# A change to a kernel

A Trainium2 kernel in raw Bass for eight cores. Each change is traced through the code before it is run; then its result is given, and at the end why.

## The inputs

From the reference program:

~~~python
kernel_name = 'mk_prb_d1_jaxref_r8_a3f553'
~~~

The reference program's inputs, by name, type and shape, before any split over the cores:

~~~text
L0_attn_hidden_states: float32 [2, 2048, 128]
L0_attn_Wqkv: float32 [128, 384]
L0_attn_bqkv: float32 [384]
L0_attn_Wout: float32 [128, 128]
L0_attn_bout: float32 [128]
L0_ffn_Wqkv: float32 [6, 128, 3072]
L0_ffn_q_scale: float32 [6, 64]
L0_ffn_k_scale: float32 [6, 64]
L0_ffn_Wo: float32 [6, 1024, 128]
L0_ffn_ln_g: float32 [6, 128]
L0_ffn_ln_b: float32 [6, 128]
L0_ffn_W1: float32 [6, 128, 682]
L0_ffn_b1: float32 [6, 682]
L0_ffn_W2: float32 [6, 341, 128]
L0_ffn_b2: float32 [6, 128]
~~~

## The kernel

This version passes the check below. Parts that the changes do not touch are left out, as marked.

~~~python
import math
from collections import namedtuple
from contextlib import ExitStack
import numpy as np
import concourse.bass as bass
from concourse import mybir
P = 128
BATCH, SEQ, D = 2, 2048, 128
DEPTH, HEADS, DH = 6, 16, 64
INNER = HEADS * DH
WIN = 32
WINS = P // WIN
HALF = DH // 2
QK_SCALE = 8.0
FF = int(D * 4 * 2 / 3)
FK = 3
FROWS = [P, P, FF - 2 * P]
NH, NDH, NM = 16, 8, 64
NL = SEQ // NM
PINV_ITERS = 6
PAIRS = NH // 2
EPS = 1e-5
CORES = 8
PER_BATCH = CORES // BATCH
REACH = 2 + WIN
SLAB_TILES = 5
SLAB = SLAB_TILES * P
HALO_TILES = 1
LOCAL = HALO_TILES + SLAB_TILES
OWN = -(-(SEQ - SLAB) // (PER_BATCH - 1))
assert OWN + REACH * (DEPTH - 1) <= SLAB
ENDS = [min(SLAB + i * OWN, SEQ) for i in range(PER_BATCH)]
# ... lines 33 to 36 left out
UH = HEADS // 2
# ... lines 38 to 44 left out
C_IDENT = C_ROT + 4 * LOCAL * DH
# ... lines 46 to 53 left out
TILES = [(layer, t) for layer in range(DEPTH) for t in range(0 if layer == 0 else HALO_TILES, LOCAL)]
FIRST = [TILES.index((layer, 0 if layer == 0 else HALO_TILES)) for layer in range(DEPTH)]
N_TILES = len(TILES)
N_UNITS = 2 * N_TILES
LAST_LAG = 8
# ... lines 59 to 62 left out
def constants(core):
    first = core % PER_BATCH == 0
    start = ENDS[core % PER_BATCH] - SLAB - HALO_TILES * P
    half = np.arange(0, DH, 2, dtype=np.float32)
# ... lines 67 to 92 left out
def after(eng, sem, n):
    if n >= 0:
        eng.wait_ge(sem, n + 1)
def run_steps(step, n_units, lag, unit, lead=0):
    for s in range(-lead, n_units + lag):
        step(lambda k: unit(s - k) if 0 <= s - k < n_units else None)
def attention_unit(g):
    n = g // 2
    return Unit(g, g % 2, n, n % 2, *TILES[n])
def plain_unit(g):
    return Unit(g, 0, g, g % 2, 0, g)
def final_unit(layer):
    return 2 * (FIRST[layer + 1] if layer + 1 < DEPTH else N_TILES) - 1 if layer >= 0 else -1
def program(nc, hid, slab, a_wqkv, a_bqkv, a_wout, a_bout, wqkv, q_scale, k_scale, wo, ln_g, ln_b, w1, b1, w2, b2,
# ... lines 107 to 109 left out
    ALU, ACT, AX = mybir.AluOpType, mybir.ActivationFunctionType, mybir.AxisListType
    ctx = ExitStack()
    with ctx:
        def sb(name, shape, dt=fp32, scope=ctx):
            return scope.enter_context(nc.sbuf_tensor(name, shape, dt))
        def sem(name):
            return ctx.enter_context(nc.semaphore(name))
        psum = ctx.enter_context(nc.psum_tensor("psum", [P, 8 * 512], fp32))
        bank = [psum[:, i * 512:(i + 1) * 512] for i in range(8)]
        xa = sb("xa", [P, LOCAL * P + 1])
        att = sb("att", [P, SLAB_TILES, D])
        consts = sb("consts", [P, C_MASK])
        rot = consts[:, C_ROT:C_IDENT].rearrange("p (k t d) -> p k t d", k=4, t=LOCAL)
        ident = consts[:, C_IDENT:C_IDENT + P]
        decay = consts[:, C_DECAY:C_DECAY + 1]
        earlier = consts[:, C_EARLIER:C_EARLIER + 1]
# ... lines 126 to 130 left out
        x_in, c_in, m_in, p_in, s_init = sem("x_in"), sem("c_in"), sem("m_in"), sem("p_in"), sem("s_init")
        s_stat, s_ln, s_norm, s_tr, s_put, f_par = (sem(n) for n in ("s_stat", "s_ln", "s_norm", "s_tr", "s_put", "f_par"))
        def rows(h):
            return slice(64 * h, 64 * h + 64)
# ... lines 135 to 157 stand in the diff
                last = nc.gpsimd.tensor_tensor(
                    tab[:, layer % 2, k, :, dst], rot[:, k, :, src * HALF:(src + 1) * HALF],
                    scales[:, k // 2, layer:layer + 1, dst].broadcast_to([P, LOCAL, HALF]), ALU.mult)
# ... lines 161 to 167 stand in the diff
            xq = sb("xq", [P, SLAB], scope=ny)
            xl = sb("xl", [P, NM], scope=ny)
            a_land, a_in = sem("a_land"), sem("a_in")
            aw = sb("aw", [P, 3 * D], scope=ny)
# ... lines 172 to 186 left out
            with ExitStack() as scope:
# ... lines 188 to 192 left out
                GROUPS = [(4 * i, 4) for i in range(CHUNKS)] + [(BT, 4), (BT + 4, LOCAL - 4)]
                BATCHES = [(0, 8), (8, LN_TILES)]
                STATS = 7
                x_first, x_zero, s_newton = sem("x_first"), sem("x_zero"), sem("s_newton")
                with nc.Block() as block:
                    @block.sync
                    def _(sp):
# ... lines 200 to 232 left out
                    def _(pool):
                        nc.gpsimd.memset(xa[64:P, 0:1], 0.0).then_inc(x_zero, 1)
                        pool.wait_ge(x_zero, 1)
                        nc.gpsimd.memset(par[:, :, :], 0.0).then_inc(f_par, 1)
                        for n in range(CHUNKS):
                            after(pool, a_kT, n)
                            c = slice(n * CHUNK, (n + 1) * CHUNK)
                            nc.gpsimd.tensor_tensor(kT_lo[:, c], kT[:, n % 2, :], kT_hi[:, c], ALU.subtract).then_inc(a_klo, 1)
                        pool.wait_ge(a_in, 64)
                        pool.wait_ge(s_init, 3)
                        nc.gpsimd.tensor_tensor(att[:, :, :], att[:, :, :], about[:, :].unsqueeze(1).broadcast_to([P, SLAB_TILES, D]),
                                                ALU.add).then_inc(a_bias, 1)
                    @block.vector
                    def _(dve):
                        mean, var, diff, r, sq = (small[:, k, :] for k in (0, 1, 2, 4, 5))
                        def moments(n):
                            first, end = BATCHES[n]
# ... lines 250 to 263 left out
                        def normalise(n):
                            first, end = BATCHES[n]
# ... lines 266 to 312 left out
                    def _(act):
# ... lines 314 to 320 left out
                        def put(n):
                            first, count = GROUPS[n]
# ... lines 323 to 334 left out
                        def step(at):
                            u = at(0)
                            if u:
                                after(act, a_k_mm, u.g)
                                after(act, a_klo, u.g - 2)
                                nc.scalar.activation(kT[:, u.slot, :], bank[2 + u.slot][:, :], ACT.Identity, bias=ab[:, 1:2])
                                nc.scalar.activation(kT_hi[:, u.n * CHUNK:(u.n + 1) * CHUNK], bank[2 + u.slot][:, :], ACT.Identity,
                                                     bias=ab[:, 1:2]).then_inc(a_kT, 1)
                                after(act, a_v_mm, u.g)
                                after(act, a_vtr, u.g - 2)
                                nc.scalar.activation(vTc[:, u.slot, :], bank[4 + u.slot][:, :], ACT.Identity,
                                                     bias=ab[:, 2:3]).then_inc(a_vT, 1)
                            u = at(1)
                            if u:
                                after(act, a_vtr, u.g)
                                nc.scalar.copy(vt[:, u.n * 4:u.n * 4 + 4, :], bank[6 + u.slot][:, :].rearrange("p (a c) -> p a c", a=4))\
                                    .then_inc(a_v, 1)
# ... lines 352 to 360 left out
                    def _(pe):
                        pe.wait_ge(c_in, 16)
                        def step(at):
                            u = at(0)
                            if u:
                                x = xb[:, u.n * CHUNK:(u.n + 1) * CHUNK]
                                after(pe, s_put, u.n)
                                after(pe, a_kT, u.g - 2)
                                nc.tensor.matmul(bank[2 + u.slot][:, :], aw[:, D:2 * D], x, start=True, stop=True).then_inc(a_k_mm, 1)
                                after(pe, a_vT, u.g - 2)
                                nc.tensor.matmul(bank[4 + u.slot][:, :], aw[:, 2 * D:3 * D], x, start=True, stop=True).then_inc(a_v_mm, 1)
                            u = at(1)
                            if u:
                                after(pe, a_vT, u.g)
                                after(pe, a_v, u.g - 2)
                                for j in range(4):
                                    last = nc.tensor.transpose(bank[6 + u.slot][:, j * P:(j + 1) * P], vTc[:, u.slot, j * P:(j + 1) * P], ident)
                                last.then_inc(a_vtr, 1)
# ... lines 379 to 403 left out
            with ExitStack() as inner:
# ... lines 405 to 411 left out
                pick = sb("pick", [P, 2, 2 * NDH], scope=inner)
                b_s, b_half, b_max, b_e, b_sum, b_rs, b_z, b_tr, b_u, b_zT, b_ztr, b_pick = (
                    sem(n) for n in ("b_s", "b_half", "b_max", "b_e", "b_sum", "b_rs", "b_z", "b_tr", "b_u", "b_zT", "b_ztr", "b_pick"))
                b_pT_act, b_pT_dve = sem("b_pT_act"), sem("b_pT_dve")
                with nc.Block() as block:
                    @block.gpsimd
                    def _(pool):
                        for k, v in enumerate((7.0, 15.0, 13.0)):
                            for h in range(2):
                                last = nc.gpsimd.tensor_scalar(idc[rows(h), k, :], ident[rows(h), rows(h)], v, None, ALU.mult)
                        last.then_inc(c_x, 1)
                    @block.vector
                    def _(dve):
# ... lines 425 to 430 stand in the diff
                            dve.wait_ge(c_x, 1)
                            dve.wait_ge(c_s, 1)
                            nc.vector.tensor_reduce(m2[:, :], s2, AX.X, ALU.max).then_inc(c_x, 1)
# ... lines 434 to 436 left out
                        def landmarks_norm():
                            dve.wait_ge(c_x, 4)
                            nc.vector.tensor_reduce(d2[:, :], e2[:, :, :], AX.X, ALU.add).then_inc(c_x, 1)
# ... lines 440 to 444 left out
                        def step(at):
# ... lines 446 to 486 left out
                    def _(act):
                        def step(at):
# ... lines 489 to 508 left out
                    def _(pe):
# ... lines 510 to 540 left out
                        def step(at):
# ... lines 542 to 574 left out
                        run_steps(step, PAIRS, 2, plain_unit)
            with ExitStack() as inner:
                x2T, viT, kvT, ti = (sb(n, [P, GR, PER, NM], scope=inner) for n in ("x2T", "viT", "kvT", "ti"))
# ... lines 578 to 584 stand in the diff
                    def product(out_bank, left_T, right, g):
                        for j in range(PER):
                            for h in range(2):
                                last = nc.tensor.matmul(out_bank[rows(h), j * NM:(j + 1) * NM], left_T[rows(h), g, j, :],
# ... lines 589 to 591 left out
                    def _(pe):
# ... lines 593 to 598 left out
                        for it in range(PINV_ITERS):
# ... lines 600 to 612 left out
                            for g in range(GR):
                                after(pe, i_t3, n + g)
                                product(bank[2 * g + 1], ti, v, g).then_inc(i_vn, 1)
# ... lines 616 to 620 left out
                        last.then_inc(y_mm_a, 1)
                    @block.sync
                    def _(sp):
                        for i in range(STAGES, PIECES):
# ... lines 625 to 631 stand in the diff
                            nc.gpsimd.tensor_copy(wqkv_hi[:, 0, c], stage[:, i % STAGES, :]).then_inc(w_high, 1)
                            pool.wait_ge(w_high, i + 1)
                            nc.gpsimd.tensor_tensor(wqkv_lo[:, 0, c], stage[:, i % STAGES, :], wqkv_hi[:, 0, c], ALU.subtract).then_inc(w_low, 1)
# ... lines 635 to 640 stand in the diff
                            n = GR * it
                            for k, (ready, done) in enumerate(((i_kv, i_t1), (i_a, i_t2), (i_b, i_t3))):
                                for g in range(GR):
                                    after(dve, ready, n + g)
                                    if k == 0:
                                        after(dve, i_vn, n + g - GR)
# ... lines 647 to 654 stand in the diff
                            after(act, c_xT, g)
                            nc.scalar.copy(x2T[:, g, :, :], lane(2 * g)).then_inc(i_v, 1)
                        for it in range(PINV_ITERS):
                            n = GR * it
                            for g in range(GR):
                                after(act, i_kvt, n + g)
                                nc.scalar.copy(kvT[:, g, :, :], lane(2 * g + 1)).then_inc(i_kvT, 1)
                            for g in range(GR):
                                after(act, i_vn, n + g)
                                nc.scalar.mul(viT[:, g, :, :], lane(2 * g + 1), 0.25).then_inc(i_v, 1)
        with ExitStack() as scope:
            def buf(name, shape, dt=fp32):
                return sb(name, shape, dt, scope)
# ... lines 668 to 672 left out
            rc, rs = (buf(n, [P, 2, 2, UH, 2, HALF]) for n in ("rc", "rs"))
# ... lines 674 to 682 left out
            oT = buf("oT", [P, 2, 2, 4, P])
            stats, mv, ve = buf("stats", [P, 2, 6]), buf("mv", [P, 2, 2]), buf("ve", [P, 2, 1])
            lv, v0, v1, vr = (buf(n, [P, 2, 1]) for n in ("lv", "v0", "v1", "vr"))
            xn = buf("xn", [P, P])
            xnT = buf("xnT", [P, P])
# ... lines 688 to 700 stand in the diff
            q_sq, k_sq, v_raw = sem("q_sq"), sem("k_sq"), sem("v_raw")
            ss_sum, ss_ready, ln_done, r0_ready = (sem(n) for n in ("ss_sum", "ss_ready", "ln_done", "r0_ready"))
            nt_sq, nt_half, r_ready = sem("nt_sq"), sem("nt_half"), sem("r_ready")
            q_used, k_used, rot_q, rot_k = sem("q_used"), sem("k_used"), sem("rot_q"), sem("rot_k")
            qn_ready, kn_ready, qT_mm, kT_mm = sem("qn_ready"), sem("kn_ready"), sem("qT_mm"), sem("kT_mm")
            qb_ready, halo_ready, kb_ready = sem("qb_ready"), sem("halo_ready"), sem("kb_ready")
            s_mm, max_done, sub_done, e_ready = (sem(n) for n in ("s_mm", "max_done", "sub_done", "e_ready"))
            den_done, rden_ready, p_ready = sem("den_done"), sem("rden_ready"), sem("p_ready")
            pT_mm, pT_ready, av_mm, oT_ready = (sem(n) for n in ("pT_mm", "pT_ready", "av_mm", "oT_ready"))
            y_mm, y_used = sem("y_mm"), sem("y_used")
            v2_ready = [sem("v2_ready0"), sem("v2_ready1")]
            v2_tail = sem("v2_tail")
            f1_mm, f1_stat, f1_mv, f1_ve, f1_ln, f1_r0, f1_nt, f1_r = (
                sem(n) for n in ("f1_mm", "f1_stat", "f1_mv", "f1_ve", "f1_ln", "f1_r0", "f1_nt", "f1_r"))
            f2_norm, f2_tr, f2_xT = (sem(n) for n in ("f2_norm", "f2_tr", "f2_xT"))
            f2_gate, f2_val, f2_gelu, f2_h, f2_y, f2_halo, f2_res = (
                sem(n) for n in ("f2_gate", "f2_val", "f2_gelu", "f2_h", "f2_y", "f2_halo", "f2_res"))
            bA, bT, bS, bX, bO, bY, bF = bank[0:2], bank[2], bank[3], bank[4], bank[5], bank[6], bank[7]
            s1 = psum[:, 0:NH * NM].rearrange("p (h m) -> p h m", m=NM)
            def before(n):
                return TILES.index((TILES[n][0] - 1, TILES[n][1]))
            def pieces_done(layer):
                return PIECES * (layer + 1)
            def tile(u):
                return u if u and u.half == 1 else None
            def first_half(u):
                return u if u and u.half == 0 else None
# ... lines 728 to 741 stand in the diff
                                s = u.g - 2 * FIRST[layer - 1]
                                for i in range(PIECES):
                                    if max(0, 2 * FIRST[layer - 1] + i - 2) == u.g:
                                        load_wqkv(sp, layer, i)
                                if s == 9:
# ... lines 747 to 757 stand in the diff
                            after(sp, v_raw, u.g)
# ... lines 759 to 762 left out
                            for x in range(2):
                                tok, by_win = vtok[:, u.slot, x, :, :, :], v2[x * 64:x * 64 + 2 * WIN, u.slot, :, :, :, :]
                                sp.dma_start(by_win[WIN:2 * WIN, 0, :, :, :], tok[0:WIN, :, :, :]).then_inc(v2_ready[u.slot], 16)
# ... lines 766 to 772 stand in the diff
                    nc.gpsimd.memset(kb[:, :, :, P:P + WIN], 0.0).then_inc(init, 1)
                    def q_normal(u):
# ... lines 775 to 777 left out
                        nc.gpsimd.tensor_tensor(qkn[:, 0, :, :], rc[:, u.half, 0, :, :, :].rearrange("p h f d -> p h (f d)"),
                                                r[:, u.half, 0:UH].unsqueeze(2).broadcast_to([P, UH, DH]), ALU.mult).then_inc(qn_ready, 1)
# ... lines 780 to 813 left out
                    def p_normal(u):
                        after(pool, rden_ready, u.g)
                        nc.gpsimd.tensor_tensor(e[:, u.half, :, :], e[:, u.half, :, :],
                                                rden[:, u.half, :].unsqueeze(2).broadcast_to([P, UH, 2 * WIN]),
                                                ALU.mult).then_inc(p_ready, 1)
                    def own_normal(t):
# ... lines 820 to 826 stand in the diff
                        run(low_and_tables, at(0))
# ... lines 828 to 835 stand in the diff
                        after(act, f2_gate, u.n)
                        after(act, f2_h, u.n - 1)
                        for k in range(FK):
                            last = nc.scalar.activation(ge[0:FROWS[k], k, :], bX[0:FROWS[k], k * P:(k + 1) * P], ACT.Gelu,
# ... lines 840 to 913 left out
                    def v_copy(u):
# ... lines 915 to 917 left out
                            act.wait_ge(v2_ready[u.slot], V2_TILE * (u.n // 2))
# ... lines 919 to 936 stand in the diff
                        run(q_square, at(0))
                        run(exponent, at(2))
                        run(k_square, at(0))
                        run(x_high, first_half(at(-1)))
                        run(q_copy, at(1))
                        run(xn_copy, tile(at(7)))
                        run(p_copy, at(3))
                        run(k_copy, at(1))
                        run(ffn_root, tile(at(6)))
# ... lines 946 to 955 stand in the diff
                    def add_to_stream(source, t, done, scalar, op0):
                        for h in range(2):
                            dst = xa[rows(h), t * P + h:(t + 1) * P + h]
# ... lines 959 to 962 left out
                    nc.vector.tensor_tensor(par_halo[:, :], par[:, 0, B_B2:B_B2 + 1], earlier, ALU.mult).then_inc(f2_halo, 1)
# ... lines 964 to 1009 left out
                    def ffn_add(v):
# ... lines 1011 to 1013 left out
                        if v.n < HALO_TILES:
                            add_to_stream(y2, v.t, f2_halo, earlier, ALU.mult)
                            dve.wait_ge(f2_halo, 2)
                            for h in range(2):
                                dst = xa[rows(h), v.t * P + h:(v.t + 1) * P + h]
# ... lines 1019 to 1034 left out
                    def attention_add(u):
# ... lines 1036 to 1038 left out
                        else:
                            for h in range(2):
                                dst = xa[rows(h), u.t * P + h:(u.t + 1) * P + h]
# ... lines 1042 to 1053 left out
                    def newton(u, f):
# ... lines 1055 to 1063 left out
                        if u:
                            after(dve, nt_sq, u.g)
                            nc.vector.scalar_tensor_tensor(out=r1[:, :], in0=r1[:, :], scalar=-0.5 * R_SCALE ** 2,
                                                           in1=ss[:, h, :], op0=ALU.mult, op1=ALU.mult).then_inc(nt_half, 1)
                        if f:
                            after(dve, f1_nt, 2 * f.n)
                            nc.vector.scalar_tensor_tensor(out=v1[:, i, :], in0=v1[:, i, :], scalar=-0.5, in1=ve[:, i, :], op0=ALU.mult,
                                                           op1=ALU.mult).then_inc(f1_nt, 1)
                        if u:
# ... lines 1073 to 1075 left out
                            nc.vector.scalar_tensor_tensor(out=r[:, h, :], in0=r1[:, :], scalar=1.5, in1=r0[:, h, :],
                                                           op0=ALU.add, op1=ALU.mult).then_inc(r_ready, 1)
                        if f:
# ... lines 1079 to 1091 stand in the diff
                            .then_inc(d_sub, 1)
                    def own_denominators(t):
# ... lines 1094 to 1103 stand in the diff
                        run(ffn_aggregate, tile(at(6)))
                        run(subtract, at(2))
                        run(ffn_normal, tile(at(7)))
                        run(ffn_variance, tile(at(6)))
                        run(ffn_add, tile(at(8)))
                        run(q_rotate, at(0))
                        run(squares, at(0))
                        run(denominators, at(2))
                        run(attention_add, tile(at(5)))
                        run(reciprocals, at(2))
# ... lines 1114 to 1123 stand in the diff
                        c, lb = slice(first + u.half * UW, first + (u.half + 1) * UW), u.layer % 2
# ... lines 1125 to 1134 left out
                    def k_turn(u):
                        after(pe, kn_ready, u.g)
                        after(pe, qb_ready, u.g)
                        for c in range(UP):
                            last = nc.tensor.transpose(bT[:, c * P:(c + 1) * P], qkn[:, 1, 2 * c:2 * c + 2, :].rearrange("p a d -> p (a d)"), ident)
                        last.then_inc(kT_mm, 1)
                    def v_project(u):
# ... lines 1142 to 1148 stand in the diff
                    def scores(u):
# ... lines 1150 to 1153 left out
                        for c in range(UP):
                            for w in range(WINS):
                                i = ((c // 2 * 2 + w // 2) * 2 + c % 2) * 2 * WIN
                                for a in range(2):
                                    at_row = (w % 2 * 2 + a) * WIN
                                    last = nc.tensor.matmul(
                                        bS[at_row:at_row + WIN, i:i + 2 * WIN], qb[rows(a), c, w * WIN:(w + 1) * WIN],
# ... lines 1161 to 1167 stand in the diff
                    def x_turn(u):
                        after(pe, y_used, u.n)
                        after(pe, f2_xT, u.n - 1)
                        nc.tensor.transpose(bF[:, 0:P], xa[:, u.t * P:(u.t + 1) * P], ident).then_inc(f1_mm, 1)
# ... lines 1172 to 1177 left out
                    def q_project(u):
                        if u.half == 0:
                            pe.wait_ge(w_low, pieces_done(u.layer))
                            after(pe, xs_low, u.n)
# ... lines 1182 to 1196 stand in the diff
                            after(pe, f2_gelu, (u.g - 5) // 2)
                        for i in range(4):
                            last = nc.tensor.transpose(bX[:, i * P:(i + 1) * P], e[:, u.half, 2 * i:2 * i + 2, :].rearrange("p a d -> p (a d)"), ident)
                        last.then_inc(pT_mm, 1)
                    def xn_turn(u):
                        after(pe, f2_norm, u.n)
                        nc.tensor.transpose(bF[:, P:2 * P], xn[:, :], ident).then_inc(f2_tr, 1)
                    def q_turn(u):
                        after(pe, qn_ready, u.g)
                        after(pe, kb_ready, u.g - 1)
                        for c in range(UP):
# ... lines 1208 to 1213 stand in the diff
                        pe.wait_ge(v2_tail, V2_TAIL * (u.n + 1))
# ... lines 1215 to 1218 left out
                        for a in range(2):
                            for w in range(WINS):
                                for h in range(2):
                                    last = nc.tensor.matmul(
                                        by_pair[rows(h), a, :, w, :], v2[:, u.slot, w, u.half, a * 2 + h, :],
# ... lines 1224 to 1239 stand in the diff
                        after(pe, d_sub, t - 1)
                        for c in range(2):
# ... lines 1242 to 1254 stand in the diff
                            last = nc.tensor.transpose(psum[:, 2 * 512 + c * P:2 * 512 + (c + 1) * P],
# ... lines 1256 to 1267 stand in the diff
                        run(scores, at(2))
                        run(value, tile(at(8)))
                        run(x_turn, tile(at(6)))
                        run(k_project, at(0))
                        run(q_project, at(0))
                        run(ffn_out, tile(at(8)))
                        run(p_turn, at(3))
                        run(xn_turn, tile(at(7)))
# ... lines 1276 to 1307 stand in the diff
    import concourse.bacc as bacc
# ... lines 1309 to 1315 left out
shared["L0_ffn_Wo"].reshape(DEPTH, HEADS // 2, P, D).transpose(0, 2, 1, 3))
    in_maps = []
    for core in range(CORES):
        batch, end = x[core // PER_BATCH], ENDS[core % PER_BATCH]
        start = end - SLAB - HALO_TILES * P
        before = np.zeros((max(-start, 0), D), x.dtype)
# ... lines 1322 to 1330 left out
    for core in range(CORES):
        i = core % PER_BATCH
        own = ENDS[i] - (ENDS[i - 1] if i else 0)
        parts.append(r.results[core]["out_x"][SLAB - own:])
    return np.concatenate(parts).reshape(BATCH, SEQ, D)
~~~

## The check

Each version is built for the chip and then run in the instruction-level simulator with its race detector on. The run must end, and the outputs must be finite and agree with the reference within bounds. A version can fail by a data race, a semaphore race, a deadlock, NaN or inf, wrong values, a read of memory that it has not written, or a refusal by the build. The simulator fills memory that was never written with NaN and refuses most reads of bytes that still belong to an earlier tile.

## Change 1, to the kernel above

~~~diff
--- before.py
+++ after.py
@@ -135,23 +135,23 @@
         stage = sb("stage", [P, STAGES, PIECE])
         wqkv_hi, wqkv_lo = sb("wqkv_hi", [P, 2, 3 * INNER], part), sb("wqkv_lo", [P, 2, 3 * INNER], part)
         w1_sb = sb("w1_sb", [P, 2, 2 * FF])
-        w2_sb = sb("w2_sb", [P, FK, D])
-        wo_sb = sb("wo_sb", [P, HEADS // 2, D])
+        w2_sb = sb("w2_sb", [P, 2, FK, D])
+        wo_sb = sb("wo_sb", [P, 2, HEADS // 2, D])
         tab = sb("tab", [P, 2, 4, LOCAL, DH])
         w_in = [sem(f"w_in{k}") for k in range(STAGES)]
-        wo_in, w1_in, w2_in = sem("wo_in"), sem("w1_in"), sem("w2_in")
+        wo_in, w1_in, w2_in = ([sem(f"{n}{k}") for k in range(2)] for n in ("wo_in", "w1_in", "w2_in"))
         w_high, w_low, f_tab = (sem(n) for n in ("w_high", "w_low", "f_tab"))
         def load_wqkv(sp, layer, i):
             k = (PIECES * layer + i) % STAGES
             after(sp, w_low, PIECES * layer + i - STAGES)
             sp.dma_start(stage[:, k, :], wqkv[layer, :, i * PIECE:(i + 1) * PIECE]).then_inc(w_in[k], 16)
         def load_wo(sp, layer):
-            sp.dma_start(wo_sb[:, :, :], wo[layer, :, :, :]).then_inc(wo_in, 16)
+            sp.dma_start(wo_sb[:, layer % 2, :, :], wo[layer, :, :, :]).then_inc(wo_in[layer % 2], 16)
         def load_w1(sp, layer):
-            sp.dma_start(w1_sb[:, layer % 2, :], w1[layer, :, :]).then_inc(w1_in, 16)
+            sp.dma_start(w1_sb[:, layer % 2, :], w1[layer, :, :]).then_inc(w1_in[layer % 2], 16)
         def load_w2(sp, layer):
-            sp.dma_start(w2_sb[:, 0:2, :], w2[layer, 0:2 * P, :].rearrange("(c p) n -> p c n", p=P)).then_inc(w2_in, 16)
-            sp.dma_start(w2_sb[0:FROWS[2], 2, :], w2[layer, 2 * P:FF, :]).then_inc(w2_in, 16)
+            sp.dma_start(w2_sb[:, layer % 2, 0:2, :], w2[layer, 0:2 * P, :].rearrange("(c p) n -> p c n", p=P)).then_inc(w2_in[layer % 2], 16)
+            sp.dma_start(w2_sb[0:FROWS[2], layer % 2, 2, :], w2[layer, 2 * P:FF, :]).then_inc(w2_in[layer % 2], 16)
         def make_table(layer, k):
             for hf in range(2):
                 dst, src = slice(hf * HALF, (hf + 1) * HALF), (hf + k) % 2
@@ -161,7 +161,10 @@
             last.then_inc(f_tab, 1)
         qTa = sb("qTa", [P, SLAB])
         klb = sb("klb", [P, NH, NM])
-        yp = sb("yp", [P, PAIRS, P + 2 * NDH])
+        yb, yT = sb("yb", [P, P]), sb("yT", [P, P])
+        yw = sb("yw", [P, PAIRS, D])
+        parity = sb("parity", [P, 2])
+        wout2 = sb("wout2", [P, 2, D])
         awout = sb("awout", [P, D])
         with ExitStack() as ny:
             xb = sb("xb", [P, SEQ], scope=ny)
@@ -425,6 +428,8 @@
                         s2 = bank[7][:, 0:PAIRS * NM].rearrange("p (n m) -> p n m", m=NM)
                         nc.vector.tensor_reduce(pick[:, :, :], ident.rearrange("p (g a c) -> p a c g", g=4, a=2), AX.X, ALU.add)\
                             .then_inc(b_pick, 1)
+                        dve.wait_ge(b_pick, 1)
+                        nc.vector.tensor_reduce(parity[:, :], pick[:, :, :], AX.X, ALU.add)
                         nc.vector.tensor_tensor(klb[:, :, :], kl[:, :].unsqueeze(1).broadcast_to([P, NH, NM]),
                                                 consts[:, C_HEAD:C_HEAD + NH].unsqueeze(2).broadcast_to([P, NH, NM]), ALU.mult)
                         def landmarks_max():
@@ -578,7 +583,7 @@
                 c_xT = sem("c_xT")
                 i_v, i_kv, i_kvt, i_kvT, i_t1, i_a, i_t2, i_b, i_t3, i_vn = (
                     sem(n) for n in ("i_v", "i_kv", "i_kvt", "i_kvT", "i_t1", "i_a", "i_t2", "i_b", "i_t3", "i_vn"))
-                y_mm_a, y_zero = sem("y_mm_a"), sem("y_zero")
+                y_mm_a = sem("y_mm_a")
                 with nc.Block() as block:
                     def lane(b):
                         return bank[b][:, 0:PER * NM].rearrange("p (j c) -> p j c", j=PER)
@@ -625,7 +630,6 @@
                             load_wqkv(sp, 0, i)
                     @block.gpsimd
                     def _(pool):
-                        nc.gpsimd.memset(yp[:, :, :], 0.0).then_inc(y_zero, 1)
                         for i in range(PIECES):
                             c = slice(i * PIECE, (i + 1) * PIECE)
                             pool.wait_ge(w_in[i % STAGES], 16 * (i // STAGES + 1))
@@ -635,6 +639,8 @@
                         pool.wait_ge(p_in, 16 * N_LOADS)
                         for k in range(4):
                             make_table(0, k)
+                        for a in range(2):
+                            nc.gpsimd.tensor_scalar(wout2[:, a, :], awout[:, :], parity[:, a:a + 1], None, ALU.mult)
                     @block.vector
                     def _(dve):
                         for it in range(PINV_ITERS):
@@ -647,8 +653,7 @@
                                     nc.vector.tensor_tensor(ti[:, g, :, :], idc[:, k, :].unsqueeze(1).broadcast_to([P, PER, NM]),
                                                             lane(2 * g), ALU.subtract).then_inc(done, 1)
                         dve.wait_ge(y_mm_a, 1)
-                        dve.wait_ge(y_zero, 1)
-                        nc.vector.tensor_copy(yp[:, :, 0:2 * NDH], bank[0][:, 0:PAIRS * 2 * NDH].rearrange("p (n c) -> p n c", c=2 * NDH))
+                        nc.vector.tensor_copy(yb[:, :], bank[0][:, 0:PAIRS * 2 * NDH])
                     @block.scalar
                     def _(act):
                         for g in range(GR):
@@ -688,13 +693,13 @@
             ge = buf("ge", [P, FK, P])
             hb = buf("hb", [P, FK, P])
             TABLE_AT = {1: (0,), 8: (1,), 9: (2, 3)}
-            OWN_START = N_UNITS
             p1 = buf("p1", [P, 2, NH, NM])
-            p1T = buf("p1T", [P, PAIRS, P])
-            oTa = buf("oTa", [P, P])
+            p1T = rc[:, :, :, :, :, :].rearrange("p a b h f d -> p (a b h f d)").rearrange("p (s n c) -> p s n c", s=2, n=PAIRS)
             m1, d1, rd1 = buf("m1", [P, NH]), buf("d1", [P, NH]), buf("rd1", [P, 2, NH])
-            d_s, d_max, d_sub, d_e, d_sum, d_rd, d_n, d_tr, d_pT, d_o, d_oT, d_y, d_add = (sem(n) for n in (
-                "d_s", "d_max", "d_sub", "d_e", "d_sum", "d_rd", "d_n", "d_tr", "d_pT", "d_o", "d_oT", "d_y", "d_add"))
+            d_s, d_max, d_sub, d_e, d_sum, d_rd, d_n, d_tr, d_pT, d_o, d_add = (sem(n) for n in (
+                "d_s", "d_max", "d_sub", "d_e", "d_sum", "d_rd", "d_n", "d_tr", "d_pT", "d_o", "d_add"))
+            y_tr, y_T, y_fold, y_ready = sem("y_tr"), sem("y_T"), sem("y_fold"), sem("y_ready")
+            fin_mm, fin_add, fin_out = sem("fin_mm"), sem("fin_add"), sem("fin_out")
             init, zeros = sem("init"), sem("zeros")
             xs_high, xs_low = sem("xs_high"), sem("xs_low")
             q_mm, k_mm, v_mm = sem("q_mm"), sem("k_mm"), sem("v_mm")
@@ -728,14 +733,13 @@
             def run(block, u):
                 if u is not None:
                     block(u)
-            def pipeline(step):
-                for s in range(-1, N_UNITS + LAST_LAG):
-                    step(lambda k: attention_unit(s - k) if 0 <= s - k < N_UNITS else None,
-                         lambda k: s - k - OWN_START if 0 <= s - k - OWN_START < SLAB_TILES else None)
+            def pipeline(step, first, end):
+                for s in range(first, end):
+                    step(lambda k: attention_unit(s - k) if 0 <= s - k < N_UNITS else None)
             with nc.Block() as block:
                 @block.sync
                 def _(sp):
-                    def step(at, own):
+                    def step(at):
                         u = at(0)
                         if u:
                             for layer in range(1, DEPTH):
@@ -747,11 +751,9 @@
                                     after(sp, f2_gate, final_unit(layer - 2) // 2)
                                     after(sp, f2_val, final_unit(layer - 2) // 2)
                                     load_w1(sp, layer)
-                                if u.g == 2 * FIRST[layer] + 4:
-                                    after(sp, y_mm, FIRST[layer] - 1)
+                                    after(sp, y_mm, final_unit(layer - 2) // 2)
                                     load_wo(sp, layer)
-                                if u.g == 2 * FIRST[layer] + 8:
-                                    after(sp, f2_y, FIRST[layer] - 1)
+                                    after(sp, f2_y, final_unit(layer - 2) // 2)
                                     load_w2(sp, layer)
                         if u and u.half == 1:
                             sp.wait_ge(init, 1)
@@ -766,7 +768,11 @@
                                 for w in range(1, WINS):
                                     sp.dma_start(by_win[:, w, :, :, :], tok[(w - 1) * WIN:(w + 1) * WIN, :, :, :])\
                                         .then_inc(v2_ready[u.slot], 16)
-                    pipeline(step)
+                    pipeline(step, -1, N_UNITS)
+                    for t in range(SLAB_TILES):
+                        after(sp, fin_add, t)
+                        sp.dma_start(out[t * P:(t + 1) * P, :], att[:, t, :]).then_inc(fin_out, 16)
+                    sp.wait_ge(fin_out, 16 * SLAB_TILES)
                 @block.gpsimd
                 def _(pool):
                     nc.gpsimd.memset(vtok[:, 1, :, :, :, :], 0.0)
@@ -820,7 +826,7 @@
                         after(pool, d_rd, t)
                         nc.gpsimd.tensor_tensor(p1[:, t % 2, :, :], p1[:, t % 2, :, :],
                                                 rd1[:, t % 2, :].unsqueeze(2).broadcast_to([P, NH, NM]), ALU.mult).then_inc(d_n, 1)
-                    def step(at, own):
+                    def step(at):
                         run(q_normal, at(1))
                         run(k_sine, at(1))
                         run(k_normal, at(1))
@@ -828,8 +834,10 @@
                         run(q_sine, at(0))
                         run(x_low, first_half(at(-1)))
                         run(p_normal, at(2))
-                        run(own_normal, own(1))
-                    pipeline(step)
+                    pipeline(step, -1, N_UNITS)
+                    pipeline(step, N_UNITS, N_UNITS + LAST_LAG + 1)
+                    for t in range(SLAB_TILES):
+                        own_normal(t)
                 @block.scalar
                 def _(act):
                     def gelu(u):
@@ -919,18 +927,21 @@
                         if u.n >= 1:
                             act.wait_ge(v2_tail, V2_TAIL * u.n)
                         nc.scalar.copy(vtok[:, u.slot, :, u.half, :, :], bA[0][:, :].rearrange("p (x c d) -> p x c d", x=2, d=DH)).then_inc(v_raw, 1)
-                    def own_o_copy(t):
-                        after(act, d_o, t)
-                        after(act, d_y, t - 1)
-                        nc.scalar.copy(oTa[:, :], bT[:, 0:P]).then_inc(d_oT, 1)
+                    def y_copy():
+                        act.wait_ge(y_tr, 1)
+                        nc.scalar.copy(yT[:, :], bX[:, 0:P]).then_inc(y_T, 1)
+                    def y_fold_copy():
+                        act.wait_ge(y_fold, 1)
+                        folded = psum[:, 4 * 512:8 * 512].rearrange("p (b c) -> p b c", b=4)[:, :, P:3 * P]
+                        nc.scalar.copy(yw[:, :, :].rearrange("p (b a) c -> p b (a c)", b=4), folded).then_inc(y_ready, 1)
                     def own_exponent(t):
                         after(act, d_sub, t)
                         nc.scalar.activation(p1[:, t % 2, :, :], p1[:, t % 2, :, :], ACT.Exp).then_inc(d_e, 1)
                     def own_p_copy(t):
                         after(act, d_tr, t)
-                        after(act, d_o, t - 1)
-                        nc.scalar.copy(p1T[:, :, :], psum[:, 2 * 512:4 * 512].rearrange("p (n c) -> p n c", n=PAIRS)).then_inc(d_pT, 1)
-                    def step(at, own):
+                        after(act, d_o, t - 2)
+                        nc.scalar.copy(p1T[:, t % 2, :, :], psum[:, 2 * 512:4 * 512].rearrange("p (n c) -> p n c", n=PAIRS)).then_inc(d_pT, 1)
+                    def step(at):
                         run(gelu, tile(at(8)))
                         run(w_high_part, at(0))
                         run(k_halo, at(1))
@@ -946,10 +957,14 @@
                         run(o_copy, at(4))
                         run(qk_root, at(0))
                         run(v_copy, at(0))
-                        run(own_o_copy, own(2))
-                        run(own_exponent, own(0))
-                        run(own_p_copy, own(1))
-                    pipeline(step)
+                    y_copy()
+                    pipeline(step, -1, 1)
+                    y_fold_copy()
+                    pipeline(step, 1, N_UNITS)
+                    pipeline(step, N_UNITS, N_UNITS + LAST_LAG + 1)
+                    for t in range(SLAB_TILES):
+                        own_exponent(t)
+                        own_p_copy(t)
                 @block.vector
                 def _(dve):
                     s_view = bS[:, :].rearrange("p (h c) -> p h c", c=2 * WIN)
@@ -1079,13 +1094,11 @@
                             after(dve, f1_nt, 2 * f.n + 1)
                             nc.vector.scalar_tensor_tensor(out=vr[:, i, :], in0=v1[:, i, :], scalar=1.5, in1=v0[:, i, :], op0=ALU.add,
                                                            op1=ALU.mult).then_inc(f1_r, 1)
-                    def own_add(t):
-                        after(dve, d_y, t)
-                        nc.vector.tensor_tensor(att[:, t, :], bS[:, 0:D], att[:, t, :], ALU.add).then_inc(d_add, 1)
-                    def own_subtract(t):
+                    def own_maximum(t):
                         after(dve, d_s, t)
                         after(dve, d_sub, t - 1)
                         nc.vector.tensor_reduce(m1[:, :], s1, AX.X, ALU.max).then_inc(d_max, 1)
+                    def own_subtract(t):
                         after(dve, d_max, t)
                         after(dve, d_tr, t - 2)
                         nc.vector.tensor_tensor(p1[:, t % 2, :, :], s1, m1[:, :].unsqueeze(2).broadcast_to([P, NH, NM]), ALU.subtract)\
@@ -1094,10 +1107,21 @@
                         after(dve, d_e, t)
                         after(dve, d_rd, t - 1)
                         nc.vector.tensor_reduce(d1[:, :], p1[:, t % 2, :, :], AX.X, ALU.add).then_inc(d_sum, 1)
+                    def own_reciprocals(t):
                         after(dve, d_sum, t)
                         after(dve, d_n, t - 2)
                         nc.vector.reciprocal(rd1[:, t % 2, :], d1[:, :]).then_inc(d_rd, 1)
-                    def step(at, own):
+                    def own_add(t):
+                        after(dve, d_o, t)
+                        nc.vector.tensor_tensor(att[:, t, :], bT[:, 0:P], att[:, t, :], ALU.add).then_inc(d_add, 1)
+                    def fin_add_x(t):
+                        after(dve, fin_mm, t)
+                        after(dve, d_add, t)
+                        for h in range(2):
+                            dst = att[:, t, 64 * h:64 * h + 64]
+                            last = nc.vector.tensor_tensor(dst, bA[h][:, 0:64], dst, ALU.add)
+                        last.then_inc(fin_add, 1)
+                    def step(at):
                         run(maximum, at(2))
                         run(hidden, tile(at(8)))
                         run(ffn_moments, tile(at(6)))
@@ -1114,10 +1138,16 @@
                         run(guard, at(0))
                         run(k_rotate, at(0))
                         newton(at(0), tile(at(6)))
-                        run(own_add, own(2))
-                        run(own_subtract, own(0))
-                        run(own_denominators, own(0))
-                    pipeline(step)
+                    pipeline(step, -1, N_UNITS)
+                    pipeline(step, N_UNITS, N_UNITS + LAST_LAG + 1)
+                    for t in range(SLAB_TILES):
+                        own_maximum(t)
+                        own_subtract(t)
+                        own_denominators(t)
+                        own_reciprocals(t)
+                        own_add(t)
+                    for t in range(SLAB_TILES):
+                        fin_add_x(t)
                 @block.tensor
                 def _(pe):
                     def project(u, out_bank, first, done):
@@ -1142,7 +1172,7 @@
                         after(pe, q_used, u.g)
                         project(u, bA[0][:, :], 2 * INNER, v_mm)
                     def gate(u):
-                        pe.wait_ge(w1_in, 16 * (u.layer + 1))
+                        pe.wait_ge(w1_in[u.layer % 2], 16 * (u.layer // 2 + 1))
                         after(pe, f2_xT, u.n)
                         after(pe, pT_ready, min(u.g + 4, N_UNITS - 1))
                         up(u, bX, FF, f2_gate)
@@ -1161,7 +1191,7 @@
                                         kb[rows(a), u.half, c, w * WIN:w * WIN + 2 * WIN], start=False, stop=True, skip_group_check=True)
                         last.then_inc(s_mm, 1)
                     def value(u):
-                        pe.wait_ge(w1_in, 16 * (u.layer + 1))
+                        pe.wait_ge(w1_in[u.layer % 2], 16 * (u.layer // 2 + 1))
                         after(pe, f2_xT, u.n)
                         after(pe, oT_ready, min(u.g + 3, N_UNITS - 1))
                         up(u, bO, 0, f2_val)
@@ -1182,15 +1212,16 @@
                         after(pe, v_raw, u.g - 1)
                         project(u, bA[0][:, :], 0, q_mm)
                     def ffn_out(u):
-                        pe.wait_ge(w2_in, 32 * (u.layer + 1))
+                        pe.wait_ge(w2_in[u.layer % 2], 32 * (u.layer // 2 + 1))
                         after(pe, f2_h, u.n)
                         after(pe, y_used, min(u.n + 1, N_TILES - 1))
                         after(pe, f2_res, u.n - 1)
                         for k in range(FK):
-                            last = nc.tensor.matmul(bY[:, P:2 * P], w2_sb[0:FROWS[k], k, :], hb[0:FROWS[k], k, :],
+                            last = nc.tensor.matmul(bY[:, P:2 * P], w2_sb[0:FROWS[k], u.layer % 2, k, :], hb[0:FROWS[k], k, :],
                                                     start=(k == 0), stop=(k == FK - 1))
                         last.then_inc(f2_y, 1)
                     def p_turn(u):
+                        pe.wait_ge(y_ready, 1)
                         after(pe, p_ready, u.g)
                         after(pe, pT_ready, u.g - 1)
                         if u.half == 0:
@@ -1208,6 +1239,7 @@
                             last = nc.tensor.transpose(bT[:, c * P:(c + 1) * P], qkn[:, 0, 2 * c:2 * c + 2, :].rearrange("p a d -> p (a d)"), ident)
                         last.then_inc(qT_mm, 1)
                     def weighted(u):
+                        pe.wait_ge(y_ready, 1)
                         pe.wait_ge(zeros, 1)
                         after(pe, pT_ready, u.g)
                         pe.wait_ge(v2_ready[u.slot], V2_TILE * (u.n // 2 + 1))
@@ -1224,16 +1256,25 @@
                                         pT[:, u.half, a * 2 + w // 2, w % 2 * 2 + h, :, :], start=True, stop=True)
                         last.then_inc(av_mm, 1)
                     def project_out(u):
-                        pe.wait_ge(wo_in, 16 * (u.layer + 1))
+                        pe.wait_ge(wo_in[u.layer % 2], 16 * (u.layer // 2 + 1))
                         after(pe, oT_ready, u.g)
                         if u.half == 0:
                             after(pe, y_used, u.n - 1)
                             after(pe, f2_res, u.n - 2)
                         for c in range(4):
-                            last = nc.tensor.matmul(bY[:, 0:P], wo_sb[:, u.half * 4 + c, :], oT[:, u.slot, u.half, c, :],
+                            last = nc.tensor.matmul(bY[:, 0:P], wo_sb[:, u.layer % 2, u.half * 4 + c, :], oT[:, u.slot, u.half, c, :],
                                                     start=(u.half == 0 and c == 0), stop=(u.half == 1 and c == 3))
                         if u.half == 1:
                             last.then_inc(y_mm, 1)
+                    def y_turn():
+                        nc.tensor.transpose(bX[:, 0:P], yb[:, :], ident).then_inc(y_tr, 1)
+                    def y_folds():
+                        pe.wait_ge(y_T, 1)
+                        for i in range(4):
+                            r = slice(32 * i, 32 * i + 32)
+                            last = nc.tensor.matmul(bank[4 + i][:, P:3 * P], yT[r, :],
+                                                    wout2[r, :, :].rearrange("p a d -> p (a d)"), start=True, stop=True)
+                        last.then_inc(y_fold, 1)
                     def own_scores(t):
                         after(pe, v_raw, N_UNITS - 1)
                         after(pe, k_used, N_UNITS - 1)
@@ -1242,13 +1283,9 @@
                             last = nc.tensor.matmul(bA[c][:, :], qTa[:, t * P:(t + 1) * P],
                                                     klb[:, c * UH:(c + 1) * UH, :].rearrange("p h m -> p (h m)"), start=True, stop=True)
                         last.then_inc(d_s, 1)
-                    def own_project(t):
-                        after(pe, d_oT, t)
-                        nc.tensor.matmul(bS[:, 0:D], oTa[:, :], awout[:, :], start=True, stop=True).then_inc(d_y, 1)
                     def own_turn(t):
                         after(pe, kb_ready, N_UNITS - 1)
                         after(pe, sub_done, N_UNITS - 1)
-                        after(pe, d_oT, t - 1)
                         after(pe, d_add, t - 1)
                         after(pe, d_n, t)
                         for c in range(PAIRS):
@@ -1256,12 +1293,20 @@
                                                        p1[:, t % 2, 2 * c:2 * c + 2, :].rearrange("p h m -> p (h m)"), ident)
                         last.then_inc(d_tr, 1)
                     def own_weighted(t):
+                        pe.wait_ge(y_ready, 1)
                         after(pe, d_pT, t)
                         for c in range(PAIRS):
-                            last = nc.tensor.matmul(bT[:, 0:P], yp[:, :, :].rearrange("p n c -> p (n c)")[:, c * P:(c + 1) * P], p1T[:, c, :],
-                                                    start=(c == 0), stop=(c == PAIRS - 1))
+                            last = nc.tensor.matmul(bT[:, 0:P], p1T[:, t % 2, c, :], yw[:, c, :], start=(c == 0), stop=(c == PAIRS - 1))
                         last.then_inc(d_o, 1)
-                    def step(at, own):
+                    def fin_turn(t):
+                        after(pe, f2_res, FIRST[DEPTH - 1] + t)
+                        after(pe, d_sub, SLAB_TILES - 1)
+                        after(pe, fin_add, t - 1)
+                        for h in range(2):
+                            at = (HALO_TILES + t) * P + h
+                            last = nc.tensor.transpose(bA[h][:, 0:64], xa[rows(h), at:at + P], ident[rows(h), rows(h)])
+                        last.then_inc(fin_mm, 1)
+                    def step(at):
                         run(k_turn, at(2))
                         run(v_project, at(1))
                         run(gate, tile(at(8)))
@@ -1276,32 +1321,17 @@
                         run(q_turn, at(1))
                         run(weighted, at(4))
                         run(project_out, at(5))
-                        run(own_scores, own(0))
-                        run(own_project, own(2))
-                        run(own_turn, own(1))
-                        run(own_weighted, own(1))
-                    pipeline(step)
-            fin_mm, fin_add, fin_out = sem("fin_mm"), sem("fin_add"), sem("fin_out")
-            with nc.Block() as block:
-                @block.tensor
-                def _(pe):
-                    for h in range(2):
-                        for t in range(SLAB_TILES):
-                            at = (HALO_TILES + t) * P + h
-                            last = nc.tensor.transpose(bank[h][:, 64 * t:64 * t + 64], xa[rows(h), at:at + P], ident[rows(h), rows(h)])
-                        last.then_inc(fin_mm, 1)
-                @block.vector
-                def _(dve):
-                    for h in range(2):
-                        after(dve, fin_mm, h)
-                        dst = att[:, :, 64 * h:64 * h + 64]
-                        nc.vector.tensor_tensor(dst, bank[h][:, 0:SLAB_TILES * 64].rearrange("p (t d) -> p t d", d=64), dst, ALU.add)\
-                            .then_inc(fin_add, 1)
-                @block.sync
-                def _(sp):
-                    after(sp, fin_add, 1)
-                    sp.dma_start(out.rearrange("(n p) d -> p n d", p=P), att[:, :, :]).then_inc(fin_out, 16)
-                    sp.wait_ge(fin_out, 16)
+                    y_turn()
+                    pipeline(step, -1, 1)
+                    y_folds()
+                    pipeline(step, 1, N_UNITS)
+                    pipeline(step, N_UNITS, N_UNITS + LAST_LAG + 1)
+                    for t in range(SLAB_TILES):
+                        own_scores(t)
+                        own_turn(t)
+                        own_weighted(t)
+                    for t in range(SLAB_TILES):
+                        fin_turn(t)
 _SHARED = ["L0_attn_Wqkv", "L0_attn_bqkv", "L0_attn_Wout", "L0_attn_bout", "L0_ffn_Wqkv", "L0_ffn_q_scale", "L0_ffn_k_scale",
            "L0_ffn_Wo", "L0_ffn_ln_g", "L0_ffn_ln_b", "L0_ffn_W1", "L0_ffn_b1", "L0_ffn_W2", "L0_ffn_b2"]
 def kernel(**inputs):
~~~

### Trace

1. Hunks in order.
- 135: `w2_sb`, `wo_sb` gain a layer-parity dimension; `wo_in`, `w1_in`, `w2_in` become pairs of semaphores.
- 161: `yp` goes; `yb`, `yT`, `yw`, `parity`, `wout2` come.
- 425: VectorE reduces `pick` to `parity`.
- 578 to 653: `y_zero` and the `yp` memset go; GpSimd makes `wout2`; VectorE copies bank 0 to `yb`.
- 688: `p1T` becomes a two-slot view of `rc`; `oTa`, `d_oT`, `d_y` go; `y_*` and `fin_*` semaphores come.
- 728 to 768: `pipeline(step, first, end)`; the `wo`/`w2` loads move to `s == 9`; the output leaves in five DMAs.
- 820 to 1138: per-engine own-attention loops after the pipeline; `y_copy`, `y_fold_copy`, `fin_add_x`.
- 1142 to 1331: parity waits, `y_turn`, `y_folds` (banks 4 to 7), `own_weighted` with swapped operands, `fin_turn`; the last block goes.

2. Weight prefetch. At layer 1, `final_unit(-1) // 2` is -1, so `after` does not wait and slot 1 is loaded untouched. At layer 2, `s == 9` is unit 21; the waits are for `y_mm` and `f2_y` of tile 5, the last layer-0 tile, which read slot 0. At layer 5, slot 1 is refilled after the last layer-3 tile. Does SP wait for something that needs SP later? Tile 5's `ffn_out` runs in PE step 19, whose `weighted` needs the V copies of unit 15; SP reaches unit 21 afterwards. No cycle.

3. Counts. `wo_in[layer % 2]` rises 16 per load; the wait is `16 * (u.layer // 2 + 1)`: layers 0, 2, 4 wait 16, 32, 48. `w2_in` gets two DMAs, and layer 4 waits 96 = 3*32. Can increments of two loads mix? The next same-parity load follows the readers of the earlier one, which passed the full wait. Full counts mean all data landed, as the Trainium skill's DMA page says. The layer-0 loads are in left-out lines; they appear to go through the same functions.

4. Parity. `ident` viewed `(g a c)` with g=4, a=2, c=16 gives pick[p,a,c]=1 when p%32 = 16a+c. Summed over c, parity[p,a]=1 when (p//16)%2 = a. The write of `pick` is awaited by `dve.wait_ge(b_pick, 1)`. `parity` is read by GpSimd one block later, across the block's end. GpSimd touches SBUF only, with a [P,1] scalar, which is legal. `awout`'s load is in left-out lines; the old code read it in `own_project`, in the pipeline block, without any wait of its own for that load.

5. Fold arithmetic. `yb` is [P, 8*16]. After `y_turn`, row 16n+c of `yT` is column c of pair n. Rows 32i to 32i+31 hold pairs 2i and 2i+1. With `wout2[r,a,:]` = `awout` masked by parity, columns P+128a onward of bank 4+i hold the sum over c for pair 2i+a. `folded` is [P,4,256] and goes to `yw` viewed `p b (a c)`, so pair n=2b+a lands in `yw[:, n, :]`. In the old form, pair c sat at 144c = 128c+16c, hence inner rows 16c onward, and was then multiplied by `awout`. The two agree.

6. Operand legality. The fold matmuls have K=32 at start partitions 0, 32, 64, 96 for both operands, and output [128,256] inside one bank. The TensorE page of the Trainium skill gives row tiles at exactly these starts. Different row tiles of one tiling mode must not write the same bank and quadrant at once; here each has its own bank 4+i. Closed.

7. Are banks 4 to 7 free? `y_turn` writes `bX[:, 0:P]`; `y_copy` waits `y_tr`; `y_folds` waits `y_T`. Only then comes `pipeline(step, 1, ...)`. The first later writers on PE are `p_turn` (step 3, waits `y_ready`), then `weighted`, `project_out` and `x_turn`, all behind it in the queue. Steps 1 and 2 touch `bA`, `bT` and `bS`. `y_ready` comes from the single copy reading all four banks.

8. Does the handshake lock? ACT step 0 ends with `v_copy(0)`, whose matmul is `v_project` in PE step 1, after `y_folds`. `y_folds` needs only `y_T`, which ACT sent before its pipeline. PE then does step 1 without needing `y_ready`, so `v_copy(0)` finishes and `y_fold_copy` follows. PE waits for `y_ready` only in step 3, and ACT has run it before its step 1. No cycle.

9. `p1T` over `rc`. 2*2*8*2*32 = 2048 = 2*8*128. Can `own_p_copy(0)` overwrite `rc` while GpSimd reads it? It waits `d_tr`, which PE raises after `own_turn`; PE had earlier waited `qn_ready` and `kn_ready` for unit N-1 in `q_turn` and `k_turn`. Those are the last printed reads of `rc`, and all rotary writes precede them. Closed.

10. Own loop, t=0, 1, 4. `own_scores(0)` fills banks 0 and 1; maximum, subtract, exponent, sum, reciprocal, `own_normal`, `own_turn` (banks 2, 3), `own_p_copy`, `own_weighted` (bank 2), `own_add`. Each link has its semaphore. At t=1 `own_scores` waits `d_sub` 0, and `own_turn` waits `d_add` 0, so bank 2 has been read. `own_weighted(t)` waits `d_pT` t, so ACT has left banks 2 and 3. At t=4 `p1T` slot 0 is rewritten after `d_o` 2; `p1` slot 0 after `d_tr` 2; `rd1` after `d_n` 2. The engine orders give no cycle: `own_add(t)` comes last on VectorE and no link before it within t needs it.

11. Product: `p1T` [128 (h m), 128 tokens] as stationary, `yw[:, c, :]` moving, gives [tokens, D] summed over eight pairs, `start` only at c=0. `att[:, t, :]` has that layout.

12. Final phase. `fin_turn(t)` waits `f2_res` of tile FIRST[5]+t, `d_sub` 4 (both readers of banks 0 and 1 are done, since the subtract follows the maximum) and `fin_add` t-1. Columns (1+t)*128+h end at 769 at most, the width of `xa`. `f2_res`'s increment is in left-out lines; its users index it by tile. The two halves go to different banks. `fin_add_x` waits `d_add`; SP waits `fin_add` t, and `fin_out` reaches 80.

13. Step range: the old end was N_UNITS+7. The new extra step N_UNITS+8 has at(8) = None, so it does nothing; `newton` accepts None twice. SP needs only units, and its run ends at N_UNITS-1.

14. Space: removed 4608+4096+512 = 9216 bytes; added 1536+4096+1024+4096+8+1024 = 11784. Growth is 2568 bytes in the last scope and 7176 in the earlier ones. The total cannot be formed from the printed lines. Semaphores grow by four.

15. Forecast: no fault follows from the printed lines. The riskiest new access is the fold into banks 4 to 7 during pipeline fill, closed by `pe.wait_ge(y_ready, 1)` in `p_turn`; next is `p1T` over `rc`, closed by the PE waits on `qn_ready` and `kn_ready`. What remains is unseen space and the unseen `f2_res` increment. A pass is expected.

Verdict before the run: it passes the check (chance of passing: 82 in 100).

### Result

The version passed the check.

## Why change 1 passed

A near version failed with a data race:

~~~text
PsumBankConflict: PSUM bank conflict (core 0): DVE READ(psum) and the earlier PE WRITE(psum) both use PSUM bank 7, partitions 0-31, and nothing orders them: the earlier instruction is PE instruction #5957 and engine DVE is only synchronized with PE instructions through #5954.
Prior Instruction I-17247 :  PE Matmult wait:S[f2_res]>=28 out=[dt.float32@psum_set+4032:[[4096, 128], [1, 64]]] in=[dt.float32@consts_set+1536:[[1698, 64], [1, 64]], dt.float32@xa_set+256:[[769, 64], [1, 128]]] start_tensor_calc=True stop_tensor_calc=True is_transpose=True tile_size=(64, 128) tile_position=(0, 0) 
[cut]
~~~

From that version to this one (the hunks that bear on the fault; one other is left out):

~~~diff
--- before.py
+++ after.py
@@ -727,8 +727,4 @@
             def pieces_done(layer):
                 return PIECES * (layer + 1)
-            def own_out(t):
-                return (bF, bY)[t % 2][:, 2 * P:3 * P]
-            def fin_half(t, h):
-                return (bF, bY)[h][:, 3 * P + 64 * (t % 2):3 * P + 64 * (t % 2) + 64]
             def tile(u):
                 return u if u and u.half == 1 else None
@@ -1118,5 +1114,5 @@
                     def own_add(t):
                         after(dve, d_o, t)
-                        nc.vector.tensor_tensor(att[:, t, :], own_out(t), att[:, t, :], ALU.add).then_inc(d_add, 1)
+                        nc.vector.tensor_tensor(att[:, t, :], bT[:, 0:P], att[:, t, :], ALU.add).then_inc(d_add, 1)
                     def fin_add_x(t):
                         after(dve, fin_mm, t)
@@ -1124,5 +1120,5 @@
                         for h in range(2):
                             dst = att[:, t, 64 * h:64 * h + 64]
-                            last = nc.vector.tensor_tensor(dst, fin_half(t, h), dst, ALU.add)
+                            last = nc.vector.tensor_tensor(dst, bA[h][:, 0:64], dst, ALU.add)
                         last.then_inc(fin_add, 1)
                     def step(at):
@@ -1300,14 +1296,14 @@
                         pe.wait_ge(y_ready, 1)
                         after(pe, d_pT, t)
-                        after(pe, d_add, t - 2)
                         for c in range(PAIRS):
-                            last = nc.tensor.matmul(own_out(t), p1T[:, t % 2, c, :], yw[:, c, :], start=(c == 0), stop=(c == PAIRS - 1))
+                            last = nc.tensor.matmul(bT[:, 0:P], p1T[:, t % 2, c, :], yw[:, c, :], start=(c == 0), stop=(c == PAIRS - 1))
                         last.then_inc(d_o, 1)
                     def fin_turn(t):
                         after(pe, f2_res, FIRST[DEPTH - 1] + t)
-                        after(pe, fin_add, t - 2)
+                        after(pe, d_sub, SLAB_TILES - 1)
+                        after(pe, fin_add, t - 1)
                         for h in range(2):
                             at = (HALO_TILES + t) * P + h
-                            last = nc.tensor.transpose(fin_half(t, h), xa[rows(h), at:at + P], ident[rows(h), rows(h)])
+                            last = nc.tensor.transpose(bA[h][:, 0:64], xa[rows(h), at:at + P], ident[rows(h), rows(h)])
                         last.then_inc(fin_mm, 1)
                     def step(at):
~~~

The risky place is the hand-over of banks from the own-attention loop to the final transposes. Here `own_add` reads `bT[:, 0:P]`, bank 2, and `fin_turn` writes `bA[h]`, banks 0 and 1. `after(pe, d_sub, SLAB_TILES - 1)` frees those banks from the score readers, and `after(pe, fin_add, t - 1)` orders each rewrite behind the addition that reads it.

The near version put both in banks 7 and 6. The prior instruction writes column 4032 = 7*512+448, reads `xa` column 256 and waits `f2_res` 28 = 26+1+1: `fin_turn(1)`, h=0. The reader is likely `own_add(4)`, whose `own_out(4)` is `bF`: VectorE is synchronized only through PE #5954, three before #5957, which fits the last `own_weighted(4)` matmul, with two `fin_turn(0)` transposes between. `after(pe, fin_add, t - 2)` waits for nothing at t=0 and 1, and PE had awaited `d_add` to tile 3 at most: `own_weighted(4)` waits for tile 2, and the `t - 1` wait of `own_turn(4)`, if it stood there too, for tile 3. `fin_add_x(0)` against `fin_turn(1)` was also unordered there; the message does not name it.

Disjoint columns do not help. The message's rule is bank and partitions; the Trainium skill's PSUM page agrees, per bank and quadrant, and says the chip raises an error (near version on a chip: not run).

The trace in hindsight. The forecast was right. Steps 10 and 12 decided it, by closing banks 0 to 3 through `d_add`, `d_sub` and `fin_add`. Recounted: `rc` holds 2048 elements, growth is 11784-9216 = 2568 bytes, semaphores rise by 3-1-2+4 = 4, and the last `xa` column ends at 769. Step 15 ranked the fold into banks 4 to 7 as riskiest; the near run failed at the final transposes instead, which step 12 had closed. Step 9 rested partly on the left-out `k_normal`, steps 3 and 4 on left-out loads, step 12 on the unseen `f2_res` increment. The pass settles the space doubt of step 14 and, for the simulator, those unseen lines.

To carry over. When a kernel's tail reuses PSUM banks across two loops, check at the seam that the first writes of the second loop wait for the last read of the first, counting whole banks and not columns; a wait on t - 2 orders nothing for the first two trips.
